# A change to a kernel

A Trainium2 kernel in raw Bass. Each change is traced through the code before it is run; then its result is given, and at the end why.

## The inputs

From the reference program:

~~~python
kernel_name = 'mk_macaron_d1_jaxref_r8_f296b4'
~~~

The reference program's inputs, by name, type and shape:

~~~text
L0_attn_x: float32 [4, 512, 128]
L0_attn_wq: float32 [128, 16, 64]
L0_attn_bq: float32 [16, 64]
L0_attn_wk: float32 [128, 16, 64]
L0_attn_bk: float32 [16, 64]
L0_attn_wv: float32 [128, 16, 64]
L0_attn_bv: float32 [16, 64]
L0_attn_wo: float32 [16, 64, 128]
L0_attn_bo: float32 [128]
L0_ffn_gate_w: float32 [128, 8]
L0_ffn_gate_b: float32 [8]
L0_ffn_w1: float32 [8, 128, 512]
L0_ffn_b1: float32 [8, 512]
L0_ffn_w2: float32 [8, 512, 128]
L0_ffn_b2: float32 [8, 128]
L0_ffn_ln_g: float32 [128]
L0_ffn_ln_b: float32 [128]
~~~

## The kernel

This version passes the check below. Parts that the changes do not touch are left out, as marked.

~~~python
from contextlib import ExitStack
import concourse.bass as bass
from concourse import mybir
ALU = mybir.AluOpType
ACT = mybir.ActivationFunctionType
F32 = mybir.dt.float32
F32R = mybir.dt.float32r
AX_X = mybir.AxisListType.X
P = 128
TILES = 16
TB = 8
BLK = TB * P
BANK = 512
E = 8
HC = 4
HP = 8
NB = 4
ST = 4
WU = 11
TEMP = 0.9
LN_EPS = 1e-5
ATT_EPS = 1e-6
FAR = -3.0e38
LAG = 2
HS = LAG + 1
FFN1, ATT, FFN2 = 0, 1, 2
def timeline():
    t = []
    unfinished = []
    def feature(*st):
        t.append(st)
        if st[0] == "K":
            t.append(("V", *st[1:]))
        finish()
        unfinished.append(("Kf" if st[0] == "K" else "Qf", *st[1:]))
    def finish():
        while unfinished:
            t.append(unfinished.pop())
    def rank(r, b, first, last):
        t.extend(("rank", r, b, i) for i in range(first, last))
    def ffn(r, first, between):
        for k in range(first, 2 * E * HC):
            b, s = divmod(k, E * HC)
            t.append(("up", r, b, s))
            t.extend(between.get((b, s), ()))
            if k >= LAG:
                t.append(("down", r, *divmod(k - LAG, E * HC)))
            t.append(("low", r, b, s))
        t.extend(("down", r, *divmod(k, E * HC)) for k in range(2 * E * HC - LAG, 2 * E * HC))
    t += [("W", 0), ("stats", FFN1, 0), ("bias",), ("norm", FFN1, 0), ("W0",), ("W", 1), ("xT", FFN1, 0, "C"),
          ("gate", FFN1, 0, "C")]
    rank(FFN1, 0, 0, 2)
    between = {(0, HC * e): [("W", e + 2)] for e in range(E)}
    between[0, 0] += [("rank", FFN1, 0, 2), ("rank", FFN1, 0, 3), ("probs", FFN1, 0)]
    between[0, 1] = [("probsT", FFN1, 0, "C")]
    between[0, 30] = [("W", 10)]
    between[0, 6] = [("stats", FFN1, 1)]
    between[0, 7] = [("norm", FFN1, 1)]
    between[0, 9] = [("xT", FFN1, 1, "C")]
    between[0, 10] = [("gate", FFN1, 1, "C")]
    for i in range(4):
        between.setdefault((0, 12 + i), []).append(("rank", FFN1, 1, i))
    between[0, 17] = [("probs", FFN1, 1)]
    between[0, 18] = [("probsT", FFN1, 1, "C")]
    between[1, 2] = [("kvbias",)]
    between[1, 4] = [("accT", FFN1, 0, "C")]
    between[1, 7] = [("addin", FFN1, 0)]
    between[1, 10] = [("stats", ATT, 0)]
    between[1, 12] = [("norm", ATT, 0)]
    between[1, 14] = [("xT", ATT, 0, "C")]
    ffn(FFN1, 0, between)
    t.append(("attention",))
    feature("K", 0, 0)
    feature("K", 0, 1)
    feature("Q", 0, 0)
    t += [("kv", 0, 0), ("accT", FFN1, 1, "A")]
# ... lines 77 to 84 left out
    t += [("kv", 0, 3), ("kvout", 0)]
    for n in range(NB - 1):
        m = n + 1
        feature("K", m, 0)
        t += [("kvT", n), ("den", n), ("denz", n, 0)]
        feature("K", m, 1)
        t += [("kv", m, 0), ("denz", n, 1), ("G", n)]
        feature("K", m, 2)
        t += [("kv", m, 1), ("z", n, 0), ("z", n, 1), ("out", n, 0)]
        feature("Q", m, 0)
        t += [("z", n, 2), ("out", n, 1)]
        feature("Q", m, 1)
        t += [("z", n, 3), ("out", n, 2)]
        feature("K", m, 3)
        feature("Q", m, 2)
        t += [("out", n, 3), ("outc", n), ("kv", m, 2)]
        if n == 0:
            t += [("stats", ATT, 1)]
        feature("Q", m, 3)
        if n == 0:
            t += [("norm", ATT, 1), ("xT", ATT, 1, "A")]
        if n == 2:
            t += [("xT", FFN2, 0, "A")]
        t += [("oT", n), ("kv", m, 3), ("kvout", m)]
        if n == 1:
            t += [("stats", FFN2, 0), ("norm", FFN2, 0)]
    n = NB - 1
    finish()
    t += [("gate", FFN2, 0, "A"), ("kvT", n), ("den", n), ("denz", n, 0), ("denz", n, 1), ("G", n)]
    rank(FFN2, 0, 0, 2)
    t += [("z", n, 0), ("z", n, 1), ("out", n, 0)]
    rank(FFN2, 0, 2, 4)
    t += [("z", n, 2), ("out", n, 1), ("probs", FFN2, 0), ("z", n, 3), ("out", n, 2), ("probsT", FFN2, 0, "A"), ("out", n, 3),
          ("outc", n), ("oT", n), ("ffn2",)]
    between = {(0, 2): [("stats", FFN2, 1)], (0, 4): [("norm", FFN2, 1)], (0, 6): [("xT", FFN2, 1, "C")],
               (0, 7): [("gate", FFN2, 1, "C")], (0, 14): [("probs", FFN2, 1)], (0, 15): [("probsT", FFN2, 1, "C")],
               (1, 4): [("accT", FFN2, 0, "C")], (1, 7): [("addin", FFN2, 0)]}
    for i in range(4):
        between[0, 10 + i] = [("rank", FFN2, 1, i)]
    ffn(FFN2, 0, between)
    t += [("accT", FFN2, 1, "C"), ("addin", FFN2, 1)]
    return t
def kernel_body(nc: bass.Bass, x_in, wq, bq, wk, bk, wv, bv, wo, bo, gate_w, gate_b,
                        w1, b1, w2, b2, ln_g, ln_b, out):
    steps = timeline()
    place, ring_use, uses, kinds = {}, {}, {"A": 0, "C": 0}, {}
    feature_use = {}
    for st in steps:
# ... lines 133 to 141 left out
            feature_use[st] = len(feature_use)
    assert set(place) == set(steps) and len(place) == len(steps)
    at = {st: i for i, st in enumerate(steps)}
    c_uses_before_attention = sum(1 for st, (r, _) in ring_use.items() if r == "C" and at[st] < at[("attention",)])
    ctx = ExitStack()
    with ctx:
        def sb(name, shape, dt=F32, scope=ctx):
            return scope.enter_context(nc.sbuf_tensor(name, shape, dt))
        def sem(name):
            return ctx.enter_context(nc.semaphore(name))
# ... lines 152 to 164 left out
        ksum = sb("ksum", [P, HP * 16])
# ... lines 166 to 190 left out
        probs = sb("probs", [P, E, TB])
# ... lines 192 to 194 left out
        hh = sb("hh", [P, HS, BLK], F32R, scope=ffn_only)
        hid = sb("hid", [P, 2, BLK], scope=ffn_only)
        hl = sb("hl", [P, HS, BLK], F32R, scope=ffn_only)
# ... lines 198 to 201 left out
        R = sb("R", [P, 2, 2 * BANK])
        X = sb("X", [P, 2, 2 * BANK])
        km = sb("km", [P, 2, 2 * BANK])
        qm = sb("qm", [P, HP, BANK])
        z2 = sb("z2", [48, BANK], F32R)
        oT = acc[:, 0, 0:BANK]
        zr = oT[0:16, :]
        psA = ctx.enter_context(nc.psum_tensor("psA", [P, 2, 2 * BANK], F32))
        psB = ctx.enter_context(nc.psum_tensor("psB", [P, 2, BANK], F32))
        psC = ctx.enter_context(nc.psum_tensor("psC", [P, 2, BANK], F32))
        table = nc.dram_tensor("gate_table", [4, E * TB, P], F32, kind="Internal").ap()
        def ps(st):
            ring, n = ring_use[st]
            return psA[:, n % 2, :] if ring == "A" else psC[:, :, :].rearrange("p a n -> p (a n)")
        def kv_ps(c):
            t = psB[:, c // 3, :] if c < 6 else psC[:, 0, :]
            return t[:, (c % 3) * (P + 1):(c % 3 + 1) * (P + 1)]
        x_loaded = [sem("x_loaded0"), sem("x_loaded1")]
        small_loaded = sem("small_loaded")
        ln_loaded = sem("ln_loaded")
        rows_loaded = sem("rows_loaded")
        att_loaded = sem("att_loaded")
# ... lines 224 to 229 left out
        w_ready = sem("w_ready")
        gw_ready = sem("gw_ready")
        cols_ready = sem("cols_ready")
        full = {"A": sem("fullA"), "C": sem("fullC")}
        b_full = sem("b_full")
        b_free = sem("b_free")
# ... lines 236 to 247 left out
        hl_ready = sem("hl_ready")
        down_done = sem("down_done")
        gated_ready = sem("gated_ready")
        acc_added = sem("acc_added")
# ... lines 252 to 255 left out
        feature_ready = sem("feature_ready")
        v_ready = sem("v_ready")
        kv_done = sem("kv_done")
        kvd_ready = sem("kvd_ready")
        kvT_ready = sem("kvT_ready")
        G_ready = sem("G_ready")
        den_full = sem("den_full")
        den_read = sem("den_read")
        z_ready = sem("z_ready")
        qz_ready = sem("qz_ready")
        out_done = sem("out_done")
# ... lines 267 to 269 left out
        def wait_full(eng, st):
            ring, n = ring_use[st]
            eng.wait_ge(full[ring], n + 1)
        def wait_left(eng, st):
            kind, a = st[0], st[1:]
            done, n = {
                "bias": (cols_ready, 1),
                "xT": (xT_ready, place[st] + 1),
                "gate": (logits_read, place[st] + 1),
                "probsT": (pT_ready, place[st] + 1),
                "up": (hid_ready, place[st] + 1),
                "accT": (acc_in_tok, place[st] + 1),
                "K": (R_ready, place[st] + 1),
                "V": (v_ready, place[st] + 1),
                "Q": (X_ready, feature_use.get(st, 0) + 1),
                "kvT": (kvT_ready, place[st] + 1),
                "G": (G_ready, place[st] + 1),
                "z": (qz_ready, place[st] + 1),
                "oT": (x_ready, x_writes.get(st, 0)),
            }[kind]
            eng.wait_ge(done, n)
        def wait_free(eng, st):
            ring, n = ring_use[st]
            slots = 2 if ring == "A" else 1
            if n >= slots:
                wait_left(eng, used_by[ring, n - slots])
        def expert_no(r, b, e):
            return (2 * (r == FFN2) + b) * E + e
        def blocks_before(r, b):
            return 2 * (r == FFN2) + b
        def x_parts(r, b):
            return {FFN1: None, ATT: ("addin", FFN1, b), FFN2: ("oT", 2 * b + 1)}[r]
        def xT_place(r, b):
            return place[next(st for st in place if st[:3] == ("xT", r, b))]
        def last_use(*kinds_blocks):
            return max(n for st, (ring, n) in ring_use.items() if ring == "A" and any(st[:len(k)] == k for k in kinds_blocks)) + 1
        x_writes = {}
        for st in steps:
# ... lines 308 to 310 left out
        for st in steps:
# ... lines 312 to 317 left out
        def _(sp):
            x_v = x_in.rearrange("n (t p) d -> p (n t) d", p=P)
            out_v = out.rearrange("n (t p) d -> p (n t) d", p=P)
            w2_v = w2.rearrange("e (c k) d -> e k c d", k=P)
            att_w = [w.rearrange("d h m -> d (h m)") for w in (wq, wk, wv)]
            sp.dma_start(x[:, 0:TB, :], x_v[:, 0:TB, :]).then_inc(x_loaded[0], 16)
            sp.dma_start(gw[:, :], gate_w).then_inc(small_loaded, 16)
            sp.dma_start(gb[:, :], gate_b.partition_broadcast(P)).then_inc(small_loaded, 16)
            sp.dma_start(rows[0:32, :], b1.rearrange("e (c k) -> (e c) k", k=P)).then_inc(rows_loaded, 16)
            sp.dma_start(rows[32:40, :], b2).then_inc(rows_loaded, 16)
            sp.dma_start(rows[40:48, :], bq.rearrange("(c j) m -> c (j m)", j=2)).then_inc(rows_loaded, 16)
            sp.dma_start(rows[48:49, :], bo.rearrange("(a d) -> a d", a=1)).then_inc(rows_loaded, 16)
            for st in steps:
                kind, a = st[0], st[1:]
                if kind == "W":
                    u, = a
                    if u >= 2:
                        sp.wait_ge(w_ready, u - 1)
                    s = stage[:, u % 2, :, :]
                    if u < E:
                        sp.dma_start(s[:, 0, :], w1[u]).then_inc(stage_loaded[u % 2], 16)
                        sp.dma_start(s[:, 1, :].rearrange("k (c d) -> k c d", c=HC), w2_v[u]).then_inc(stage_loaded[u % 2], 16)
                    else:
                        sp.dma_start(s.rearrange("p a n -> p (a n)"), att_w[u - E]).then_inc(stage_loaded[u % 2], 32)
                    if u == 1:
                        sp.dma_start(x[:, TB:TILES, :], x_v[:, TB:TILES, :]).then_inc(x_loaded[1], 16)
                        sp.dma_start(gain[:, :], ln_g.partition_broadcast(P)).then_inc(ln_loaded, 16)
                        sp.dma_start(shift[:, :], ln_b.partition_broadcast(P)).then_inc(ln_loaded, 16)
                    if u == 8:
                        sp.dma_start(wo_sb[:, :, :], wo.rearrange("(c j) m d -> (j m) c d", j=2)).then_inc(att_loaded, 16)
                elif kind == "kvbias":
                    sp.wait_ge(w_ready, WU)
                    sp.dma_start(bkv[:, 0, :], bk.rearrange("h m -> (h m)").partition_broadcast(P)).then_inc(att_loaded, 16)
                    sp.dma_start(bkv[:, 1, :], bv.rearrange("h m -> (h m)").partition_broadcast(P)).then_inc(att_loaded, 16)
                elif kind == "probsT":
                    n = place[st]
                    sp.wait_ge(pT_ready, n + 1)
                    sp.dma_start(table[n], pT[:, :]).then_inc(table_stored, 16)
                elif kind == "down" and a[2] % HC == 0:
                    r, b, s = a
                    e = s // HC
                    g = expert_no(r, b, e)
                    sp.wait_ge(table_stored, 16 * (blocks_before(r, b) + 1))
                    if g >= 2:
                        sp.wait_ge(b_free, 2 * (g - 1))
                    row = table[blocks_before(r, b), e * TB:(e + 1) * TB, :].rearrange("t p -> (t p)")
                    sp.dma_start(pb[:, g % 2, :], row.partition_broadcast(P)).then_inc(pb_loaded[g % 2], 16)
                elif kind == "ffn2":
                    sp.wait_ge(out_done, NB * HP // 2)
                elif kind == "addin" and a[0] == FFN2:
                    b = a[1]
                    sp.wait_ge(x_ready, x_writes[st])
                    sp.dma_start(out_v[:, b * TB:(b + 1) * TB, :], x[:, b * TB:(b + 1) * TB, :]).then_inc(stored, 16)
            sp.wait_ge(stored, 32)
        @block.tensor
        def _(pe):
            def split3(o, ah, al, bh, bl, start, stop):
                nc.tensor.matmul(o, ah, bh, start=start, stop=False)
                nc.tensor.matmul(o, ah, bl, start=False, stop=False)
                return nc.tensor.matmul(o, al, bh, start=False, stop=stop)
            for st in steps:
# ... lines 379 to 384 left out
                    nc.tensor.transpose(ps(st)[:, 0:49], rows[:, :], ident[0:49, 0:49]).then_inc(full["C"], 1)
# ... lines 386 to 425 left out
                elif kind == "down":
# ... lines 427 to 435 left out
                    for j in range(2):
                        cs = slice(j * BANK, (j + 1) * BANK)
                        if c == 0 and g > 0:
                            pe.wait_ge(b_free, 2 * (g - 1) + j + 1)
                        last = split3(psB[:, j, :], wh, wl, hh[:, k % HS, cs], hl[:, k % HS, cs], c == 0, c == HC - 1)
                        if c == HC - 1 and j == 0:
                            last.then_inc(b_full, 1)
                    last.then_inc(down_done, 1)
                elif kind == "accT":
                    r, b, ring = a
# ... lines 446 to 469 left out
                elif kind == "kv":
# ... lines 471 to 474 left out
                    if i == 0 and n == 0:
                        pe.wait_ge(b_free, 2 * 2 * E)
                        wait_left(pe, last_c)
                    if i == 0 and n > 0:
                        pe.wait_ge(kvd_ready, n)
                    for c in range(HP):
                        last = nc.tensor.matmul(kv_ps(c), km[:, ti % 2, c * P:(c + 1) * P], vt[:, ti % 2, c, :],
                                                start=(i == 0 and c % 3 == 0), stop=(i == ST - 1), skip_group_check=True)
                    last.then_inc(kv_done, 1)
                elif kind == "kvT":
                    n, = a
# ... lines 486 to 489 left out
                elif kind == "G":
                    n, = a
                    pe.wait_ge(kvT_ready, n + 1)
                    pe.wait_ge(att_loaded, 48)
                    for c in range(HP):
                        last = nc.tensor.matmul(ps(st)[:, c * P:(c + 1) * P], kvTs[:, c, :], wo_sb[:, c, :], start=True, stop=True)
                    last.then_inc(full["A"], 1)
                elif kind == "den":
                    n, = a
                    pe.wait_ge(kvd_ready, n + 1)
                    pe.wait_ge(feature_ready, feature_use[("Q", n, 3)] + 1)
                    if n > 0:
                        pe.wait_ge(oT_ready, n)
                    for c in range(HP):
                        last = nc.tensor.matmul(psC[0:16, 1, :], ksum[:, 16 * c:16 * (c + 1)], qm[:, c, :],
                                                start=(c == 0), stop=(c == HP - 1))
                    last.then_inc(den_full, 1)
                elif kind == "z":
                    n, j = a
# ... lines 509 to 513 left out
                elif kind == "out":
                    n, j = a
                    pe.wait_ge(qz_ready, HP // 2 * n + j + 1)
                    pe.wait_ge(G_ready, n + 1)
                    if j == 0:
                        pe.wait_ge(den_read, n + 1)
                    for c in (2 * j, 2 * j + 1):
                        last = nc.tensor.matmul(psC[:, 1, :], Gs[:, c, :], qm[:, c, :], start=(c == 0), stop=(c == HP - 1))
                    last.then_inc(out_done, 1)
                elif kind == "oT":
                    n, = a
# ... lines 525 to 529 left out
        def _(act):
            for st in steps:
# ... lines 532 to 550 left out
                elif kind == "up":
                    r, b, s = a
                    k = blocks_before(r, b) * E * HC + s
                    if k == 0:
                        act.wait_ge(cols_ready, 1)
                        act.wait_ge(consts_ready, 1)
                    wait_full(act, st)
                    if k >= HS:
                        act.wait_ge(down_done, k - HS + 1)
                    if k >= 2:
                        act.wait_ge(hl_ready, k - 1)
                    bias = cols[:, s:s + 1]
                    nc.scalar.activation(hh[:, k % HS, :], ps(st), ACT.Gelu, bias=bias)
                    nc.scalar.activation(hid[:, k % 2, :], ps(st), ACT.Gelu, bias=bias).then_inc(hid_ready, 1)
                elif kind == "accT":
                    r, b, ring = a
                    wait_full(act, st)
                    earlier = [s2 for s2 in steps[:at[st]] if s2[0] == "xT"]
                    act.wait_ge(full[ring_use[earlier[-1]][0]], ring_use[earlier[-1]][1] + 1)
                    if place[st]:
                        act.wait_ge(x_ready, x_writes[[s2 for s2 in steps[:at[st]] if s2[0] == "addin"][-1]])
                    nc.scalar.copy(tok[:, :, :].rearrange("p t d -> p (t d)"), ps(st)).then_inc(acc_in_tok, 1)
                elif kind == "attention":
                    act.wait_ge(down_done, 2 * E * HC)
                    act.wait_ge(hl_ready, 2 * E * HC)
                    act.wait_ge(acc_added, 2 * E)
                    act.wait_ge(w_ready, WU)
                elif kind == "K":
                    n, i = a
                    k = feature_use[st]
                    act.wait_ge(R_ready, ST * n + i + 1)
                    if k >= 2:
                        act.wait_ge(feature_ready, k - 1)
                    nc.scalar.activation(X[:, k % 2, :], R[:, k % 2, :], ACT.Exp)
                    nc.scalar.activation(R[:, k % 2, :], R[:, k % 2, :], ACT.Relu).then_inc(X_ready, 1)
# ... lines 586 to 596 left out
                elif kind == "kvout":
                    n, = a
                    act.wait_ge(kv_done, ST * (n + 1))
                    act.wait_ge(consts_ready, 1)
                    if n > 0:
                        act.wait_ge(den_full, n)
                    for hf in range(2):
                        ps_ = slice(64 * hf, 64 * hf + 64)
                        B3 = psB[ps_, :, 0:3 * (P + 1)].rearrange("p a (c m) -> p a c m", c=3)
# ... lines 606 to 612 left out
                elif kind == "kvT":
                    n, = a
                    wait_full(act, st)
                    nc.scalar.copy(kvTs[:, :, :].rearrange("p c m -> p (c m)"), ps(st)).then_inc(kvT_ready, 1)
                elif kind == "G":
                    n, = a
                    wait_full(act, st)
                    if n > 0:
                        act.wait_ge(out_done, HP // 2 * n)
                    nc.scalar.copy(Gs[:, :, :].rearrange("p c m -> p (c m)"), ps(st)).then_inc(G_ready, 1)
                elif kind == "outc":
                    n, = a
                    act.wait_ge(out_done, HP // 2 * (n + 1))
                    if n > 0:
                        act.wait_ge(full["A"], ring_use[("oT", n - 1)][1] + 1)
                    nc.scalar.activation(oT[:, :], psC[:, 1, :], ACT.Identity, bias=cols[:, 48:49]).then_inc(oT_ready, 1)
                elif kind == "ffn2":
                    act.wait_ge(out_done, NB * HP // 2)
                    act.wait_ge(full["A"], ring_use[("oT", NB - 1)][1] + 1)
        @block.vector
        def _(dve):
            link_count = [0]
            def link(ins):
                link_count[0] += 1
                ins.then_inc(dve_chain, 1)
                dve.wait_ge(dve_chain, link_count[0])
            def block_stats(src):
                for t in range(TB):
                    last = nc.vector.bn_stats(bst[:, t, :], src(t))
                link(last)
                for t in range(TB):
                    last = nc.vector.bn_aggr(mv[:, t, :], bst[:, t, :])
                last.then_inc(stats_ready, 1)
            def bc(v):
                return v.unsqueeze(2).to_broadcast([P, TB, E])
            for st in steps:
                kind, a = st[0], st[1:]
                if kind == "W" and a[0] == 0:
                    dve.wait_ge(small_loaded, 32)
                    link(nc.vector.tensor_copy(gwh[:, :], gw[:, :]))
                    nc.vector.tensor_tensor(gwl[:, :], gw[:, :], gwh[:, :].bitcast(F32), ALU.subtract).then_inc(gw_ready, 2)
                elif kind == "stats":
# ... lines 655 to 712 left out
                elif kind == "low":
                    r, b, s = a
                    k = blocks_before(r, b) * E * HC + s
                    dve.wait_ge(hid_ready, k + 1)
                    if k >= HS:
                        dve.wait_ge(down_done, k - HS + 1)
                    nc.vector.tensor_tensor(hl[:, k % HS, :], hid[:, k % 2, :], hh[:, k % HS, :].bitcast(F32),
                                            ALU.subtract).then_inc(hl_ready, 1)
                elif kind == "down" and a[2] % HC == HC - 1:
                    r, b, s = a
# ... lines 723 to 726 left out
                    if e == 0 and (r, b) != (FFN1, 0) and (r, b) != (FFN1, 1):
                        pr = ("accT", FFN1, b, "A" if b else "C")
                        dve.wait_ge(full[pr[3]], ring_use[pr][1] + 1)
                    if g >= 2:
                        dve.wait_ge(acc_added, g - 1)
                    for j in range(2):
                        cs = slice(j * BANK, (j + 1) * BANK)
# ... lines 734 to 745 left out
                elif kind == "addin":
# ... lines 747 to 755 left out
                    xb = x[:, b * TB:(b + 1) * TB, :]
                    dve.wait_ge(x_shifted, blocks_before(r, b) + 1)
                    nc.vector.tensor_tensor(xb, xb, tok[:, :, :], ALU.add).then_inc(x_ready, 1)
                elif kind == "attention":
                    dve.wait_ge(down_done, 2 * E * HC)
                    dve.wait_ge(acc_added, 2 * E)
                    dve.wait_ge(w_ready, WU)
                    dve.wait_ge(att_loaded, 48)
                    link(nc.vector.memset(z2[:, :].bitcast(F32), 0.0))
                elif kind == "K":
                    n, i = a
                    k = feature_use[st]
                    wait_full(dve, st)
                    if k >= 2:
                        dve.wait_ge(feature_ready, k - 1)
                    nc.vector.tensor_tensor(R[:, k % 2, :], ps(st), bkv[:, 0, :], ALU.add).then_inc(R_ready, 1)
                elif kind == "V":
                    n, i = a
# ... lines 774 to 779 left out
                elif kind in ("Kf", "Qf"):
                    n, i = a
                    k = feature_use[(kind[0], n, i)]
                    dve.wait_ge(X_ready, k + 1)
                    if kind == "Kf":
                        ti = ST * n + i
                        if ti >= 2:
                            dve.wait_ge(kv_done, ti - 1)
                        dst = km[:, ti % 2, :]
                    else:
                        if n > 0:
                            dve.wait_ge(out_done, HP // 2 * (n - 1) + i + 1)
                        dst = qm[:, 2 * i:2 * i + 2, :].rearrange("p c n -> p (c n)")
                    nc.vector.scalar_tensor_tensor(dst, X[:, k % 2, :], 1.0, R[:, k % 2, :], ALU.min, ALU.add)\
                        .then_inc(feature_ready, 1)
                elif kind == "denz":
                    n, hf = a
                    if hf == 0:
                        dve.wait_ge(den_full, n + 1)
                        if n > 0:
                            dve.wait_ge(full["A"], ring_use[("oT", n - 1)][1] + 1)
                        nc.vector.tensor_scalar(zr[:, :], psC[0:16, 1, :], ATT_EPS, None, ALU.add).then_inc(den_read, 1)
                        dve.wait_ge(den_read, n + 1)
                    cs = slice(hf * BANK // 2, (hf + 1) * BANK // 2)
                    link(nc.vector.reciprocal(zr[:, cs], zr[:, cs]))
                    if hf == 0 and n > 0:
                        dve.wait_ge(full["A"], ring_use[("z", n - 1, 3)][1] + 1)
                    link(nc.vector.tensor_copy(z2[0:16, cs], zr[:, cs]))
                    last = nc.vector.tensor_tensor(z2[32:48, cs], zr[:, cs], z2[0:16, cs].bitcast(F32), ALU.subtract)
# ... lines 809 to 815 left out
                elif kind == "oT":
                    n, = a
                    wait_full(dve, st)
                    xb = x[:, ST * n:ST * (n + 1), :]
                    nc.vector.tensor_tensor(xb, xb, ps(st)[:, 0:BANK].rearrange("p (t d) -> p t d", t=ST),
                                            ALU.add).then_inc(x_ready, 1)
                elif kind == "ffn2":
                    dve.wait_ge(out_done, NB * HP // 2)
        @block.gpsimd
        def _(pool):
            link_count = [0]
            def link(ins):
                link_count[0] += 1
                ins.then_inc(pool_chain, 1)
                pool.wait_ge(pool_chain, link_count[0])
            link(nc.gpsimd.memset(ident[:, :], 0.0))
            link(nc.gpsimd.affine_select(out=ident[:, :], in_=ident[:, :], compare_op=ALU.not_equal, fill=1.0, base=0,
                                         pattern=[[-1, P]], channel_multiplier=1))
            nc.gpsimd.memset(half[:, :], -0.5)
            link(nc.gpsimd.memset(hid[0:48, 0, :], 0.0))
            for row in (0, 32):
                v = hid[0:48, 0, :].rearrange("k (c j m) -> k c j m", c=HP, j=2)
                link(nc.gpsimd.affine_select(out=v, in_=v, compare_op=ALU.not_equal, fill=1.0, base=-row,
                                             pattern=[[-2, HP], [-1, 2], [0, P // 2]], channel_multiplier=1))
            nc.gpsimd.tensor_copy(pick[:, :, :].rearrange("k c m -> k (c m)"), hid[0:48, 0, :])
            for e in range(E):
                nc.gpsimd.memset(order[:, e:e + 1], float(E - e))
            nc.gpsimd.memset(vt[:, :, :, P:P + 1], 1.0)
            nc.gpsimd.memset(ksum[:, :], 0.0)
            nc.gpsimd.memset(kvd[:, :, :], 0.0).then_inc(consts_ready, 1)
            for st in steps:
                kind, a = st[0], st[1:]
                if kind in ("stats", "accT"):
                    n = sum(s2[0] in ("accT", "stats") for s2 in steps[:at[st]])
                    pool.wait_ge(stats_ready, n + 1)
                    link(nc.gpsimd.tensor_scalar(ve[:, :], mv[:, :, 1], LN_EPS, 1.0, ALU.add, ALU.mult))
                    nc.gpsimd.tensor_tensor(rstd[:, :], ve[:, :], half[:, :], ALU.pow).then_inc(rstd_ready, 1)
                    if kind == "stats" and st[1:] == (FFN1, 0):
                        pool.wait_ge(ln_loaded, 32)
                        link(nc.gpsimd.tensor_scalar(gain[:, :], gain[:, :], 0.5, 1.0, ALU.mult, ALU.mult))
                        link(nc.gpsimd.tensor_scalar(shift[:, :], shift[:, :], 0.5, 1.0, ALU.mult, ALU.mult))
                if kind == "W" and a[0] > 0:
                    u, = a
                    pool.wait_ge(stage_loaded[u % 2], 32 * (u // 2 + 1))
                    s = stage[:, u % 2, :, :]
                    h, l = (Wh[:, u, :, :], Wl[:, u, :, :]) if u < E else (
                        Ah[:, u - E, :].rearrange("p (a n) -> p a n", a=2), Al[:, u - E, :].rearrange("p (a n) -> p a n", a=2))
                    link(nc.gpsimd.tensor_copy(h, s))
                    if u == 1:
                        pool.wait_ge(w_ready, 1)
                    nc.gpsimd.tensor_tensor(l, s, h.bitcast(F32), ALU.subtract).then_inc(w_ready, 1)
                elif kind == "norm" and a[0] != ATT:
                    r, b = a
                    pool.wait_ge(tok_ready, tok_writes[st])
                    xb = x[:, b * TB:(b + 1) * TB, :]
                    nc.gpsimd.tensor_tensor(xb, xb, shift[:, :].unsqueeze(1).to_broadcast([P, TB, P]), ALU.add)\
                        .then_inc(x_shifted, 1)
                elif kind == "down" and a[2] % HC == HC - 1:
                    r, b, s = a
                    e = s // HC
                    g = expert_no(r, b, e)
                    pool.wait_ge(b_free, 2 * (g + 1))
                    if g:
                        pool.wait_ge(acc_added, g)
                    if e == 0:
                        pool.engine_nop().then_inc(acc_added, 1)
                    else:
                        nc.gpsimd.tensor_tensor(acc[:, b, :], acc[:, b, :], gated[:, g % 2, :], ALU.add).then_inc(acc_added, 1)
_INS = ['L0_attn_x', 'L0_attn_wq', 'L0_attn_bq', 'L0_attn_wk', 'L0_attn_bk', 'L0_attn_wv', 'L0_attn_bv', 'L0_attn_wo',
        'L0_attn_bo', 'L0_ffn_gate_w', 'L0_ffn_gate_b', 'L0_ffn_w1', 'L0_ffn_b1', 'L0_ffn_w2', 'L0_ffn_b2',
        'L0_ffn_ln_g', 'L0_ffn_ln_b']
_OUTS = [((4, 512, 128), 'float32')]
def kernel(**inputs):
# ... lines 889 to 894 left out
    for name in _INS:
        a = _np.ascontiguousarray(inputs[name])
        arrays[f"in_{name}_dram"] = a
        args.append(nc.dram_tensor(f"in_{name}_dram", a.shape, _mybir.dt.from_np(a.dtype), kind="ExternalInput").ap())
    for i, (shape, dtype) in enumerate(_OUTS):
        dt = _mybir.dt.from_np(_np.dtype(dtype))
        args.append(nc.dram_tensor(f"out_{i}_dram", shape, dt, kind="ExternalOutput").ap())
# ... lines 902 to 906 left out
~~~

## The check

Each version is built for the chip and then run in the instruction-level simulator with its race detector on. The run must end, and the outputs must be finite and agree with the reference within bounds. A version can fail by a data race, a semaphore race, a deadlock, NaN or inf, wrong values, a read of memory that it has not written, or a refusal by the build. The simulator fills memory that was never written with NaN and refuses most reads of bytes that still belong to an earlier tile.

## Change 1, to the kernel above

~~~diff
--- before.py
+++ after.py
@@ -38,7 +38,7 @@
             t.append(unfinished.pop())
     def rank(r, b, first, last):
         t.extend(("rank", r, b, i) for i in range(first, last))
-    def ffn(r, first, between):
+    def ffn(r, between, first=0):
         for k in range(first, 2 * E * HC):
             b, s = divmod(k, E * HC)
             t.append(("up", r, b, s))
@@ -46,8 +46,7 @@
             if k >= LAG:
                 t.append(("down", r, *divmod(k - LAG, E * HC)))
             t.append(("low", r, b, s))
-        t.extend(("down", r, *divmod(k, E * HC)) for k in range(2 * E * HC - LAG, 2 * E * HC))
-    t += [("W", 0), ("stats", FFN1, 0), ("bias",), ("norm", FFN1, 0), ("W0",), ("W", 1), ("xT", FFN1, 0, "C"),
+    t += [("W", 0), ("stats", FFN1, 0), ("norm", FFN1, 0), ("xT", FFN1, 0, "C"), ("W0",), ("W", 1), ("bias",),
           ("gate", FFN1, 0, "C")]
     rank(FFN1, 0, 0, 2)
     between = {(0, HC * e): [("W", e + 2)] for e in range(E)}
@@ -57,20 +56,21 @@
     between[0, 6] = [("stats", FFN1, 1)]
     between[0, 7] = [("norm", FFN1, 1)]
     between[0, 9] = [("xT", FFN1, 1, "C")]
-    between[0, 10] = [("gate", FFN1, 1, "C")]
+    between[0, 11] = [("gate", FFN1, 1, "C")]
     for i in range(4):
         between.setdefault((0, 12 + i), []).append(("rank", FFN1, 1, i))
     between[0, 17] = [("probs", FFN1, 1)]
-    between[0, 18] = [("probsT", FFN1, 1, "C")]
+    between[0, 19] = [("probsT", FFN1, 1, "C")]
     between[1, 2] = [("kvbias",)]
     between[1, 4] = [("accT", FFN1, 0, "C")]
     between[1, 7] = [("addin", FFN1, 0)]
     between[1, 10] = [("stats", ATT, 0)]
     between[1, 12] = [("norm", ATT, 0)]
     between[1, 14] = [("xT", ATT, 0, "C")]
-    ffn(FFN1, 0, between)
-    t.append(("attention",))
-    feature("K", 0, 0)
+    ffn(FFN1, between)
+    b_last = E * HC - 1
+    t += [("K", 0, 0), ("down", FFN1, 1, b_last - 1), ("V", 0, 0), ("down", FFN1, 1, b_last)]
+    unfinished.append(("Kf", 0, 0))
     feature("K", 0, 1)
     feature("Q", 0, 0)
     t += [("kv", 0, 0), ("accT", FFN1, 1, "A")]
@@ -85,24 +85,29 @@
     t += [("kv", 0, 3), ("kvout", 0)]
     for n in range(NB - 1):
         m = n + 1
+        finish()
         feature("K", m, 0)
-        t += [("kvT", n), ("den", n), ("denz", n, 0)]
+        t += [("kvT", n)]
+        finish()
+        t += [("den", n, 0), ("denz", n, 0), ("den", n, 1), ("kv", m, 0), ("denz", n, 1)]
         feature("K", m, 1)
-        t += [("kv", m, 0), ("denz", n, 1), ("G", n)]
+        t += [("G", n), ("z", n, 0)]
         feature("K", m, 2)
-        t += [("kv", m, 1), ("z", n, 0), ("z", n, 1), ("out", n, 0)]
+        t += [("out", n, 0), ("z", n, 1), ("kv", m, 1)]
         feature("Q", m, 0)
-        t += [("z", n, 2), ("out", n, 1)]
+        t += [("out", n, 1), ("z", n, 2)]
         feature("Q", m, 1)
-        t += [("z", n, 3), ("out", n, 2)]
+        t += [("out", n, 2), ("z", n, 3)]
+        feature("Q", m, 2)
+        if n == 0:
+            t += [("stats", ATT, 1)]
         feature("K", m, 3)
-        feature("Q", m, 2)
         t += [("out", n, 3), ("outc", n), ("kv", m, 2)]
         if n == 0:
-            t += [("stats", ATT, 1)]
+            t += [("norm", ATT, 1)]
         feature("Q", m, 3)
         if n == 0:
-            t += [("norm", ATT, 1), ("xT", ATT, 1, "A")]
+            t += [("xT", ATT, 1, "A")]
         if n == 2:
             t += [("xT", FFN2, 0, "A")]
         t += [("oT", n), ("kv", m, 3), ("kvout", m)]
@@ -110,19 +115,20 @@
             t += [("stats", FFN2, 0), ("norm", FFN2, 0)]
     n = NB - 1
     finish()
-    t += [("gate", FFN2, 0, "A"), ("kvT", n), ("den", n), ("denz", n, 0), ("denz", n, 1), ("G", n)]
+    t += [("gate", FFN2, 0, "A"), ("den", n, 0)]
     rank(FFN2, 0, 0, 2)
-    t += [("z", n, 0), ("z", n, 1), ("out", n, 0)]
+    t += [("denz", n, 0), ("den", n, 1)]
     rank(FFN2, 0, 2, 4)
-    t += [("z", n, 2), ("out", n, 1), ("probs", FFN2, 0), ("z", n, 3), ("out", n, 2), ("probsT", FFN2, 0, "A"), ("out", n, 3),
-          ("outc", n), ("oT", n), ("ffn2",)]
-    between = {(0, 2): [("stats", FFN2, 1)], (0, 4): [("norm", FFN2, 1)], (0, 6): [("xT", FFN2, 1, "C")],
-               (0, 7): [("gate", FFN2, 1, "C")], (0, 14): [("probs", FFN2, 1)], (0, 15): [("probsT", FFN2, 1, "C")],
+    t += [("probs", FFN2, 0), ("denz", n, 1), ("kvT", n), ("G", n), ("probsT", FFN2, 0, "A"), ("up", FFN2, 0, 0),
+          ("z", n, 0), ("z", n, 1), ("low", FFN2, 0, 0), ("out", n, 0), ("z", n, 2), ("out", n, 1), ("z", n, 3),
+          ("up", FFN2, 0, 1), ("out", n, 2), ("out", n, 3), ("low", FFN2, 0, 1), ("outc", n)]
+    between = {(0, 2): [("oT", n)], (0, 4): [("stats", FFN2, 1)], (0, 6): [("norm", FFN2, 1)], (0, 8): [("xT", FFN2, 1, "C")],
+               (0, 10): [("gate", FFN2, 1, "C")], (0, 16): [("probs", FFN2, 1)], (0, 18): [("probsT", FFN2, 1, "C")],
                (1, 4): [("accT", FFN2, 0, "C")], (1, 7): [("addin", FFN2, 0)]}
     for i in range(4):
-        between[0, 10 + i] = [("rank", FFN2, 1, i)]
-    ffn(FFN2, 0, between)
-    t += [("accT", FFN2, 1, "C"), ("addin", FFN2, 1)]
+        between[0, 12 + i] = [("rank", FFN2, 1, i)]
+    ffn(FFN2, between, LAG)
+    t += [("down", FFN2, 1, b_last - 1), ("down", FFN2, 1, b_last), ("accT", FFN2, 1, "C"), ("addin", FFN2, 1)]
     return t
 def kernel_body(nc: bass.Bass, x_in, wq, bq, wk, bk, wv, bv, wo, bo, gate_w, gate_b,
                         w1, b1, w2, b2, ln_g, ln_b, out):
@@ -142,7 +148,7 @@
             feature_use[st] = len(feature_use)
     assert set(place) == set(steps) and len(place) == len(steps)
     at = {st: i for i, st in enumerate(steps)}
-    c_uses_before_attention = sum(1 for st, (r, _) in ring_use.items() if r == "C" and at[st] < at[("attention",)])
+    c_uses_before_attention = sum(1 for st, (r, _) in ring_use.items() if r == "C" and at[st] < at[("K", 0, 0)])
     ctx = ExitStack()
     with ctx:
         def sb(name, shape, dt=F32, scope=ctx):
@@ -216,6 +222,8 @@
         def kv_ps(c):
             t = psB[:, c // 3, :] if c < 6 else psC[:, 0, :]
             return t[:, (c % 3) * (P + 1):(c % 3 + 1) * (P + 1)]
+        def den_ps(hf):
+            return psC[0:16, hf, 0:BANK // 2]
         x_loaded = [sem("x_loaded0"), sem("x_loaded1")]
         small_loaded = sem("small_loaded")
         ln_loaded = sem("ln_loaded")
@@ -297,6 +305,8 @@
             return (2 * (r == FFN2) + b) * E + e
         def blocks_before(r, b):
             return 2 * (r == FFN2) + b
+        def slot(k):
+            return (k - 2 * E * HC) % HS
         def x_parts(r, b):
             return {FFN1: None, ATT: ("addin", FFN1, b), FFN2: ("oT", 2 * b + 1)}[r]
         def xT_place(r, b):
@@ -358,12 +368,12 @@
                     e = s // HC
                     g = expert_no(r, b, e)
                     sp.wait_ge(table_stored, 16 * (blocks_before(r, b) + 1))
+                    if (r, b, e) == (FFN2, 0, 0):
+                        sp.wait_ge(out_done, NB * HP // 2)
                     if g >= 2:
                         sp.wait_ge(b_free, 2 * (g - 1))
                     row = table[blocks_before(r, b), e * TB:(e + 1) * TB, :].rearrange("t p -> (t p)")
                     sp.dma_start(pb[:, g % 2, :], row.partition_broadcast(P)).then_inc(pb_loaded[g % 2], 16)
-                elif kind == "ffn2":
-                    sp.wait_ge(out_done, NB * HP // 2)
                 elif kind == "addin" and a[0] == FFN2:
                     b = a[1]
                     sp.wait_ge(x_ready, x_writes[st])
@@ -437,7 +447,7 @@
                         cs = slice(j * BANK, (j + 1) * BANK)
                         if c == 0 and g > 0:
                             pe.wait_ge(b_free, 2 * (g - 1) + j + 1)
-                        last = split3(psB[:, j, :], wh, wl, hh[:, k % HS, cs], hl[:, k % HS, cs], c == 0, c == HC - 1)
+                        last = split3(psB[:, j, :], wh, wl, hh[:, slot(k), cs], hl[:, slot(k), cs], c == 0, c == HC - 1)
                         if c == HC - 1 and j == 0:
                             last.then_inc(b_full, 1)
                     last.then_inc(down_done, 1)
@@ -477,6 +487,7 @@
                         wait_left(pe, last_c)
                     if i == 0 and n > 0:
                         pe.wait_ge(kvd_ready, n)
+                        pe.wait_ge(den_read, 2 * n - 1)
                     for c in range(HP):
                         last = nc.tensor.matmul(kv_ps(c), km[:, ti % 2, c * P:(c + 1) * P], vt[:, ti % 2, c, :],
                                                 start=(i == 0 and c % 3 == 0), stop=(i == ST - 1), skip_group_check=True)
@@ -495,13 +506,14 @@
                         last = nc.tensor.matmul(ps(st)[:, c * P:(c + 1) * P], kvTs[:, c, :], wo_sb[:, c, :], start=True, stop=True)
                     last.then_inc(full["A"], 1)
                 elif kind == "den":
-                    n, = a
+                    n, hf = a
                     pe.wait_ge(kvd_ready, n + 1)
                     pe.wait_ge(feature_ready, feature_use[("Q", n, 3)] + 1)
-                    if n > 0:
+                    if hf == 1 and n > 0:
                         pe.wait_ge(oT_ready, n)
                     for c in range(HP):
-                        last = nc.tensor.matmul(psC[0:16, 1, :], ksum[:, 16 * c:16 * (c + 1)], qm[:, c, :],
+                        last = nc.tensor.matmul(den_ps(hf), ksum[:, 16 * c:16 * (c + 1)],
+                                                qm[:, c, hf * BANK // 2:(hf + 1) * BANK // 2],
                                                 start=(c == 0), stop=(c == HP - 1))
                     last.then_inc(den_full, 1)
                 elif kind == "z":
@@ -516,7 +528,7 @@
                     pe.wait_ge(qz_ready, HP // 2 * n + j + 1)
                     pe.wait_ge(G_ready, n + 1)
                     if j == 0:
-                        pe.wait_ge(den_read, n + 1)
+                        pe.wait_ge(den_read, 2 * (n + 1))
                     for c in (2 * j, 2 * j + 1):
                         last = nc.tensor.matmul(psC[:, 1, :], Gs[:, c, :], qm[:, c, :], start=(c == 0), stop=(c == HP - 1))
                     last.then_inc(out_done, 1)
@@ -554,13 +566,16 @@
                     if k == 0:
                         act.wait_ge(cols_ready, 1)
                         act.wait_ge(consts_ready, 1)
+                    if r == FFN2 and b == 0 and s == 0:
+                        act.wait_ge(feature_ready, len(feature_use))
+                        act.wait_ge(kv_done, NB * ST)
                     wait_full(act, st)
                     if k >= HS:
                         act.wait_ge(down_done, k - HS + 1)
                     if k >= 2:
                         act.wait_ge(hl_ready, k - 1)
                     bias = cols[:, s:s + 1]
-                    nc.scalar.activation(hh[:, k % HS, :], ps(st), ACT.Gelu, bias=bias)
+                    nc.scalar.activation(hh[:, slot(k), :], ps(st), ACT.Gelu, bias=bias)
                     nc.scalar.activation(hid[:, k % 2, :], ps(st), ACT.Gelu, bias=bias).then_inc(hid_ready, 1)
                 elif kind == "accT":
                     r, b, ring = a
@@ -570,15 +585,13 @@
                     if place[st]:
                         act.wait_ge(x_ready, x_writes[[s2 for s2 in steps[:at[st]] if s2[0] == "addin"][-1]])
                     nc.scalar.copy(tok[:, :, :].rearrange("p t d -> p (t d)"), ps(st)).then_inc(acc_in_tok, 1)
-                elif kind == "attention":
-                    act.wait_ge(down_done, 2 * E * HC)
-                    act.wait_ge(hl_ready, 2 * E * HC)
-                    act.wait_ge(acc_added, 2 * E)
-                    act.wait_ge(w_ready, WU)
                 elif kind == "K":
                     n, i = a
                     k = feature_use[st]
                     act.wait_ge(R_ready, ST * n + i + 1)
+                    if k == 0:
+                        act.wait_ge(down_done, 2 * E * HC)
+                        act.wait_ge(hl_ready, 2 * E * HC)
                     if k >= 2:
                         act.wait_ge(feature_ready, k - 1)
                     nc.scalar.activation(X[:, k % 2, :], R[:, k % 2, :], ACT.Exp)
@@ -599,7 +612,8 @@
                     act.wait_ge(kv_done, ST * (n + 1))
                     act.wait_ge(consts_ready, 1)
                     if n > 0:
-                        act.wait_ge(den_full, n)
+                        act.wait_ge(den_full, 2 * n)
+                        act.wait_ge(kvT_ready, n)
                     for hf in range(2):
                         ps_ = slice(64 * hf, 64 * hf + 64)
                         B3 = psB[ps_, :, 0:3 * (P + 1)].rearrange("p a (c m) -> p a c m", c=3)
@@ -613,6 +627,8 @@
                 elif kind == "kvT":
                     n, = a
                     wait_full(act, st)
+                    if n == 0:
+                        act.wait_ge(b_free, 2 * 2 * E)
                     nc.scalar.copy(kvTs[:, :, :].rearrange("p c m -> p (c m)"), ps(st)).then_inc(kvT_ready, 1)
                 elif kind == "G":
                     n, = a
@@ -626,9 +642,6 @@
                     if n > 0:
                         act.wait_ge(full["A"], ring_use[("oT", n - 1)][1] + 1)
                     nc.scalar.activation(oT[:, :], psC[:, 1, :], ACT.Identity, bias=cols[:, 48:49]).then_inc(oT_ready, 1)
-                elif kind == "ffn2":
-                    act.wait_ge(out_done, NB * HP // 2)
-                    act.wait_ge(full["A"], ring_use[("oT", NB - 1)][1] + 1)
         @block.vector
         def _(dve):
             link_count = [0]
@@ -648,6 +661,7 @@
             for st in steps:
                 kind, a = st[0], st[1:]
                 if kind == "W" and a[0] == 0:
+                    nc.vector.memset(z2[:, :].bitcast(F32), 0.0)
                     dve.wait_ge(small_loaded, 32)
                     link(nc.vector.tensor_copy(gwh[:, :], gw[:, :]))
                     nc.vector.tensor_tensor(gwl[:, :], gw[:, :], gwh[:, :].bitcast(F32), ALU.subtract).then_inc(gw_ready, 2)
@@ -716,7 +730,11 @@
                     dve.wait_ge(hid_ready, k + 1)
                     if k >= HS:
                         dve.wait_ge(down_done, k - HS + 1)
-                    nc.vector.tensor_tensor(hl[:, k % HS, :], hid[:, k % 2, :], hh[:, k % HS, :].bitcast(F32),
+                    if r == FFN2 and b == 0 and s < HS:
+                        dve.wait_ge(kv_done, NB * ST)
+                        if s:
+                            dve.wait_ge(out_done, (NB - 1) * HP // 2 + s)
+                    nc.vector.tensor_tensor(hl[:, slot(k), :], hid[:, k % 2, :], hh[:, slot(k), :].bitcast(F32),
                                             ALU.subtract).then_inc(hl_ready, 1)
                 elif kind == "down" and a[2] % HC == HC - 1:
                     r, b, s = a
@@ -727,6 +745,8 @@
                     if e == 0 and (r, b) != (FFN1, 0) and (r, b) != (FFN1, 1):
                         pr = ("accT", FFN1, b, "A" if b else "C")
                         dve.wait_ge(full[pr[3]], ring_use[pr][1] + 1)
+                    if (r, b, e) == (FFN2, 0, 0):
+                        dve.wait_ge(out_done, NB * HP // 2)
                     if g >= 2:
                         dve.wait_ge(acc_added, g - 1)
                     for j in range(2):
@@ -756,16 +776,13 @@
                     xb = x[:, b * TB:(b + 1) * TB, :]
                     dve.wait_ge(x_shifted, blocks_before(r, b) + 1)
                     nc.vector.tensor_tensor(xb, xb, tok[:, :, :], ALU.add).then_inc(x_ready, 1)
-                elif kind == "attention":
-                    dve.wait_ge(down_done, 2 * E * HC)
-                    dve.wait_ge(acc_added, 2 * E)
-                    dve.wait_ge(w_ready, WU)
-                    dve.wait_ge(att_loaded, 48)
-                    link(nc.vector.memset(z2[:, :].bitcast(F32), 0.0))
                 elif kind == "K":
                     n, i = a
                     k = feature_use[st]
                     wait_full(dve, st)
+                    if k == 0:
+                        dve.wait_ge(down_done, 2 * E * HC)
+                        dve.wait_ge(att_loaded, 48)
                     if k >= 2:
                         dve.wait_ge(feature_ready, k - 1)
                     nc.vector.tensor_tensor(R[:, k % 2, :], ps(st), bkv[:, 0, :], ALU.add).then_inc(R_ready, 1)
@@ -783,10 +800,14 @@
                     dve.wait_ge(X_ready, k + 1)
                     if kind == "Kf":
                         ti = ST * n + i
+                        if ti == 0:
+                            dve.wait_ge(hl_ready, 2 * E * HC)
                         if ti >= 2:
                             dve.wait_ge(kv_done, ti - 1)
                         dst = km[:, ti % 2, :]
                     else:
+                        if n == 0 and i == 0:
+                            dve.wait_ge(acc_added, 2 * E)
                         if n > 0:
                             dve.wait_ge(out_done, HP // 2 * (n - 1) + i + 1)
                         dst = qm[:, 2 * i:2 * i + 2, :].rearrange("p c n -> p (c n)")
@@ -794,13 +815,12 @@
                         .then_inc(feature_ready, 1)
                 elif kind == "denz":
                     n, hf = a
-                    if hf == 0:
-                        dve.wait_ge(den_full, n + 1)
-                        if n > 0:
-                            dve.wait_ge(full["A"], ring_use[("oT", n - 1)][1] + 1)
-                        nc.vector.tensor_scalar(zr[:, :], psC[0:16, 1, :], ATT_EPS, None, ALU.add).then_inc(den_read, 1)
-                        dve.wait_ge(den_read, n + 1)
+                    if hf == 0 and n > 0:
+                        dve.wait_ge(full["A"], ring_use[("oT", n - 1)][1] + 1)
+                    dve.wait_ge(den_full, 2 * n + hf + 1)
                     cs = slice(hf * BANK // 2, (hf + 1) * BANK // 2)
+                    nc.vector.tensor_scalar(zr[:, cs], den_ps(hf), ATT_EPS, None, ALU.add).then_inc(den_read, 1)
+                    dve.wait_ge(den_read, 2 * n + hf + 1)
                     link(nc.vector.reciprocal(zr[:, cs], zr[:, cs]))
                     if hf == 0 and n > 0:
                         dve.wait_ge(full["A"], ring_use[("z", n - 1, 3)][1] + 1)
@@ -819,8 +839,6 @@
                     xb = x[:, ST * n:ST * (n + 1), :]
                     nc.vector.tensor_tensor(xb, xb, ps(st)[:, 0:BANK].rearrange("p (t d) -> p t d", t=ST),
                                             ALU.add).then_inc(x_ready, 1)
-                elif kind == "ffn2":
-                    dve.wait_ge(out_done, NB * HP // 2)
         @block.gpsimd
         def _(pool):
             link_count = [0]
~~~

### Trace

1. Hunks in order.
   - `ffn` takes `first=0` and no longer appends the two tail "down" steps. At the start, xT now precedes "W0" and "bias".
   - gate and probsT of FFN1 block 1 move by one slot. The "attention" step goes; K(0,0) and V(0,0) are interleaved with the last two downs.
   - The attention loop is reordered and "den" is split into halves. The end starts two FFN2 ups early and moves oT(3) into `between[0, 2]`.
   - `c_uses_before_attention` is counted from K(0,0). `den_ps(hf)` names psC bank `hf`, 256 columns. `slot(k)` replaces `k % HS`.
   - "ffn2" waits go; waits appear on SP down, ACT up, DVE low and DVE down.
   - kv gains `den_read`, out needs `2 * (n + 1)`, kvout needs `den_full, 2 * n` and `kvT_ready, n`, and kvT(0) needs `b_free`.
   - The z2 memset moves to "W" 0. K(0,0), Kf and Qf get first-trip waits. denz works on halves.

2. Start: is `ident` ready for xT if only bias waited for it? The PE prologue is left out. The pool links both ident writes before its loop. xT needs tok from norm, norm needs `rstd_ready`, and that comes from the pool after those links. The order is therefore carried transitively. Ring C is xT (0), bias (1), gate (2). bias waits for `xT_ready`, gate for `cols_ready`, and both are earlier in the timeline. ACT's first up waits for `cols_ready, 1`.

3. End of FFN1. The steps are up 63, down 61, low 63, K, down 62, V, down 63. On DVE, K waits `down_done, 2 * E * HC` = 64. Can PE reach that? K takes the ring A place of up 62 and V that of up 63, both freed by ACT's `hid_ready`. Down 62 and 63 need `hl_ready` 63 and 64, from lows ahead of K on DVE. Up 63 needs `down_done` 61, which downs 0..60 supply. PE gets through, so there is no cycle.
   The DVE half of down(1,31), expert 15, follows V. kv(0,0) waits `b_free` 32, and it follows Q(0,0). This closes too.

4. Shared bytes. Lines after hl are left out, but the new waits fit a layout in which R, X, km, qm are placed over the FFN buffers and z2 follows: hh 0–12288, hid to 20480, hl to 32768; R to 8192, X to 16384, km to 24576, qm to 40960, z2 to 43008.
   - R over hh 0 and 1: DVE has waited for all downs, and down 63 needs `hl_ready` 64.
   - X[0] over hh slot 2, X[1] over hid[0]: ACT K with k=0 waits `down_done` and `hl_ready` 64.
   - km[0] over hid[1]: Kf(0) waits `hl_ready`. km[1] over hl slot 0: the downs are done.
   - qm over hl slots 1, 2 and a further FFN buffer: Qf(0,0) waits `acc_added, 2 * E`, before any later Qf.
   - The dropped `w_ready, WU`: `att_loaded, 48` includes kvbias DMAs issued after SP's `w_ready, WU`, so DVE has it, and ACT through `R_ready`.

5. `slot`: k=0 gives (−64)%3=2, k=63 gives 2, k=64 gives 0, 65 gives 1, 66 gives 2. Writers (ACT, DVE) and reader (PE) all use it, and a slot recurs every 3, so `down_done, k - HS + 1` still guards it.

6. Return to FFN2. Up 64 waits `feature_ready, len(feature_use)` (16 K and 16 Q, 32) and `kv_done` 16, covering R, X and km. Low 64 writes hl slot 0 (km[1]): kv_done. Low 65 writes 24576–28672 = qm 0:2: out_done 13 is out(3,0). Low 66 writes qm 2:4: out_done 14 is out(3,1). These match.
   The next FFN buffers wait `out_done` 16 on SP and on DVE down. Last reads of z2 (z(3,3)) precede out(3,3) on PE, so those are covered as well.
   acc[:,0] is oT: DVE writes it at down(0,3), emitted at k=5; its oT(3) step at k=2 does `wait_full`, so PE has read oT.

7. z2 memset at "W" 0, unlinked. If z2 lies over a FFN buffer, FFN1 overwrites rows 16–31 afterwards. Does that damage z? Rows 0–15 and 32–47 are rewritten by denz every n. `pick` has ones only through `for row in (0, 32)`, giving rows 0–15 and 32–47; rows 16–31 stay 0. Finite leftovers times 0 add nothing. Under the other placement the zeros survive. In that case the bytes were written through z2 and are finite; under an overlap they would belong to a FFN buffer, and the check refuses most such reads. PE reads after DVE's later writes, which follow `acc_added` 16, so the order holds.

8. den halves. den(n,0) writes psC bank 0, where kv c=6,7 accumulate. It waits `kvd_ready, n + 1`, so kvout has read; kv(m,0) comes later and waits `den_read, 2 * n - 1`. For m=1 that is 1 (denz(0,0)); for m=2, 3 (denz(1,0)). c=6 starts with the flag and clears bits across its quadrants; the Trainium skill says a `first_mm` clears the whole bank over the quadrants written, so c=7 overwrites correctly.
   den(n,1) writes bank 1 after `oT_ready, n`; out(n,0) waits `den_read` 2(n+1). While DVE reads one bank, PE writes the other. The skill reports different banks run clean.
   kvout(n) rewrites ksum after `den_full, 2 * n`, both halves of n−1, and kvd after `kvT_ready, n`.

9. denz. For n=0 it waits den_full 1, then 2; n=3 gives 7 and 8. zr is overwritten after full of oT(n−1) for half 0; half 1 follows on DVE. Each half is `den_read`-waited before reciprocal, and the remaining links are kept. z_ready's increments are partly left out, unchanged. All operands are 16 partitions and 256 columns, legal for DVE.

10. Loop order, m=1. The top `finish()` emits Qf(0,3); K, V, kvT, then Kf(1,0); den(0,0) needs Qf(0,3), kv(1,0) needs Kf(1,0). Qf(1,0) needs out_done 1, Qf(1,1) 2, Qf(1,2) 3 and Qf(1,3) 4. Each out precedes: Qf(1,1) comes with Q(1,2), after out(0,1); Qf(1,2) with K(1,3), after out(0,2); Qf(1,3) next trip. kv(1,2) needs Kf(1,2), emitted at Q(1,0); kv(1,3) needs Kf(1,3), emitted at Q(1,3). The trip m=2 repeats this. At n=3, ring A runs gate, kvT, G, probsT, up 64, z0, z1; each waits for the use two back, whose consumer is earlier. Up 65 needs hl_ready 64, from low(0,0) before it; up 66 needs down_done 64 and hl_ready 65. No wait points forward.

11. kvT(0) on ACT: does dropping `acc_added` expose kvTs? PE reaches kvT after kv(0,3), whose Kf follows Qf(0,0) and its `acc_added` 16 on DVE; `b_free` 32 is added. Gs is later still.

12. oT(3) at (0,2) precedes stats(FFN2,1) at (0,4) and xT at (0,8); `x_writes` is computed from the steps. The guard of ring C against outc is left out, and outc still precedes it.

13. Weighing. No fault follows from the printed lines. The riskiest new access is den(n,0) in the kv bank, closed by `pe.wait_ge(den_read, 2 * n - 1)` and `kvd_ready, n + 1`; next is z2's early zeroing, which holds if z2 lies outside the FFN buffers. What remains is the left-out prologue and allocation lines. The forecast is a pass.

Verdict before the run: it passes the check (chance of passing: 82 in 100).

### Result

The version passed the check.

## Why change 1 passed

A near version failed with a data race:

~~~text
RaceCondition: Single-core race (core 0)
WRITE(hl) without proper synchronization with prior op READ(qm) which is PE instruction #1539, but this WRITE is only synchronized with PE instructions through #1538.
Prior Instruction I-2141 :  PE Matmult wait:S[den_read]>=8 out=[dt.float32@psC_set+512:[[1024, 128], [1, 512]]] in=[dt.float32@qm_set:[[4096, 128], [1, 512]], dt.float32@Gs_set:[[1024, 128], [1, 128]]] start_tensor_calc=True stop_tensor_calc=False tile_size=(128, 128) tile_position=(0, 0) 
[cut]
~~~

From that version to this one:

~~~diff
--- before.py
+++ after.py
@@ -306,4 +306,6 @@
         def blocks_before(r, b):
             return 2 * (r == FFN2) + b
+        def slot(k):
+            return (k - 2 * E * HC) % HS
         def x_parts(r, b):
             return {FFN1: None, ATT: ("addin", FFN1, b), FFN2: ("oT", 2 * b + 1)}[r]
@@ -446,5 +448,5 @@
                         if c == 0 and g > 0:
                             pe.wait_ge(b_free, 2 * (g - 1) + j + 1)
-                        last = split3(psB[:, j, :], wh, wl, hh[:, k % HS, cs], hl[:, k % HS, cs], c == 0, c == HC - 1)
+                        last = split3(psB[:, j, :], wh, wl, hh[:, slot(k), cs], hl[:, slot(k), cs], c == 0, c == HC - 1)
                         if c == HC - 1 and j == 0:
                             last.then_inc(b_full, 1)
@@ -574,5 +576,5 @@
                         act.wait_ge(hl_ready, k - 1)
                     bias = cols[:, s:s + 1]
-                    nc.scalar.activation(hh[:, k % HS, :], ps(st), ACT.Gelu, bias=bias)
+                    nc.scalar.activation(hh[:, slot(k), :], ps(st), ACT.Gelu, bias=bias)
                     nc.scalar.activation(hid[:, k % 2, :], ps(st), ACT.Gelu, bias=bias).then_inc(hid_ready, 1)
                 elif kind == "accT":
@@ -733,5 +735,5 @@
                         if s:
                             dve.wait_ge(out_done, (NB - 1) * HP // 2 + s)
-                    nc.vector.tensor_tensor(hl[:, k % HS, :], hid[:, k % 2, :], hh[:, k % HS, :].bitcast(F32),
+                    nc.vector.tensor_tensor(hl[:, slot(k), :], hid[:, k % 2, :], hh[:, slot(k), :].bitcast(F32),
                                             ALU.subtract).then_inc(hl_ready, 1)
                 elif kind == "down" and a[2] % HC == HC - 1:
~~~

The easiest place to break is the early `("low", FFN2, 0, 0)`, listed before `("out", n, 0)` with n = 3. For s = 0 it waits `kv_done` but not `out_done`: `if s:` gives only s = 1 and 2 the waits 13 and 14. It must therefore write an hl slot holding no live qm.

`slot(k)` ensures that: slot(64) = 0, slot(65) = 1, slot(66) = 2. If the attention buffers are packed over the FFN ones (allocation lines left out), hl slot 0 is km[1], covered by `kv_done`. Slot 1 is qm chunks 0 and 1, and slot 2 is chunks 2 and 3, last read by out(3,0) and out(3,1), which 13 and 14 await.

The near version used `k % HS`: 64 % 3 = 1, so s = 0 wrote slot 1 with no `out_done` wait. Its message fits: the unordered write is to hl, and the prior read is a Matmult taking the first 512 columns of qm, waiting `S[den_read]>=8` = 2 * (3 + 1), starting a sum in psC's second bank. That is out(3,0). The message names hl but no slot. Low 65 and every later low on DVE come after the wait for out_done 13, which out(3,0) itself supplies, so the writer is low 64.

The deciding rule, from code and message: a write that overlaps another engine's reads needs a wait reaching the last read. PE, ACT and DVE use the same `slot`, so writers and reader agree.

On a chip. No chip run of this version is shown, and a pass in the simulator leaves that open.

The trace in hindsight. The forecast was right. Steps 5 and 6 decided it: slot 0 for k = 64, then out_done 13 and 14 matched to slots 1 and 2. The near version already had the out_done waits and lacked only `slot`, so its waits did not match its slots; step 13 ranked den(n,0) as riskiest instead.

Step 10 is false in "Up 65 needs hl_ready 64, from low(0,0) before it". FFN1's lows 0 to 63 already give 64; low(FFN2,0,0) gives 65, which up 66 awaits. The no-deadlock finding stands.

Steps 4, 6 and 7 rest on an assumed layout, step 12 partly on left-out lines. The near message confirms that hl overlaps qm. The pass settles, for the simulator, the doubts over z2's early memset and the ring C guard.

To carry over. When a ring buffer shares bytes with another phase's buffers and that phase is overlapped, compute the slot of the first trips from the global index and match each slot's bytes to the wait placed on that trip.
